# A change to a kernel

A Trainium2 kernel in raw Bass. Each change is traced through the code before it is run; then its result is given, and at the end why.

## The inputs

From the reference program:

~~~python
kernel_name = 'mk_decoder_postln_d1_seqx_r4_7a6ce6'
~~~

The reference program's inputs, by name, type and shape:

~~~text
x: float32 [4, 512, 256]
ctx_1024: float32 [4, 512, 256]
L0_attn_Wq: float32 [256, 256]
L0_attn_bq: float32 [256]
L0_attn_Wk: float32 [256, 256]
L0_attn_bk: float32 [256]
L0_attn_Wv: float32 [256, 256]
L0_attn_bv: float32 [256]
L0_attn_Wo: float32 [256, 256]
L0_attn_bo: float32 [256]
L0_xattn_Wq: float32 [256, 256]
L0_xattn_bq: float32 [256]
L0_xattn_Wk: float32 [256, 256]
L0_xattn_bk: float32 [256]
L0_xattn_Wv: float32 [256, 256]
L0_xattn_bv: float32 [256]
L0_xattn_Wo: float32 [256, 256]
L0_xattn_bo: float32 [256]
L0_ffn_gate_w: float32 [256, 8]
L0_ffn_gate_b: float32 [8]
L0_ffn_w1: float32 [8, 256, 1024]
L0_ffn_b1: float32 [8, 1024]
L0_ffn_w2: float32 [8, 1024, 256]
L0_ffn_b2: float32 [8, 256]
L0_ffn_ws1: float32 [256, 1024]
L0_ffn_bs1: float32 [1024]
L0_ffn_ws2: float32 [1024, 256]
L0_ffn_bs2: float32 [256]
~~~

## The kernel

This version passes the check below. Parts that the changes do not touch are left out, as marked.

~~~python
from contextlib import ExitStack
import concourse.bass as bass
from concourse import mybir
F = mybir.dt.float32
FR = mybir.dt.float32r
I32 = mybir.dt.int32
# ... lines 7 to 12 stand in the diff
NT = S // P
KD = D // P
E, HID = 8, 1024
NH = HID // P
HEADS, DH = 16, 16
HALF = HEADS // 2
PT_BANK = (0, 1, 4, 5)
QK_BANK = (6, 4, 7, 5)
UNITS = 16
SCALE1 = 1.0 / 16.0
# ... lines 23 to 26 left out
LOOPS = (TILES - 4) // 2
REST = 2 + 2 * LOOPS
SLOTS = TILES * P
CT = 2 * P
CHUNKS = T // CT
EARLY = 4
WARM = 24
WARM_B = 16
WARM_G = 5
WARM_E = 20
# ... lines 37 to 44 stand in the diff
          w1_d, b1T_d, w2_d, b2_d, ws1_d, bs1T_d, ws2_d, bs2_d, out_d):
    ctx = ExitStack()
    with ctx:
        def sb(name, shape, dt=F, stack=ctx):
            return stack.enter_context(nc.sbuf_tensor(name, shape, dt))
        def sem(name):
# ... lines 51 to 57 stand in the diff
        zero = sb("zero", [P, 1, 1])
        causal = sb("causal", [P, P])
        brow = sb("brow", [P, 3, D])
        bcol = sb("bcol", [P, 5, KD])
        logits = sb("logits", [P, B * NT, E])
        half_pow = sb("half_pow", [P, NT])
        stats = sb("stats", [P, NT, 6])
        mv = sb("mv", [P, 2, NT, 2])
        rstd = sb("rstd", [P, 2, NT])
        var_eps = sb("var_eps", [P, 2, NT])
# ... lines 68 to 70 left out
        pad_end = sb("pad_end", [P, TILES, 2])
        att = ExitStack()
        W_s = [sb("w1_s", [P, 4, 2, KD, D], FR, att)]
        q_stack = sb("q_stack", [P, HEADS, S], FR, att)
        W_s.append(sb("w2_s", [P, 4, 2, KD, D], FR, att))
        k_stack = sb("k_stack", [P, HEADS // 2, S], FR, att)
        a_s = sb("a_s", [P, 2, KD, S], FR, att)
        c_s = sb("c_s", [P, 2, KD, S], FR, att)
        q_s = sb("q_s", [P, KD, 2, S], FR, att)
        k_s = sb("k_s", [P, KD, 2, S], FR, att)
# ... lines 81 to 86 stand in the diff
        c_raw = sb("c_raw", [P, KD, S], F, att)
        v_wait = c_raw[:, :, :].rearrange("p k t -> p (k t)").rearrange("p (n d) -> p n d", n=NT)
        res = sb("res", [P, 2, NT, D], F, att)
        v_aug = sb("v_aug", [P, NT, HEADS, 32], F, att)
        pT = sb("pT", [P, 2, 2, 768], F, att)
        probs = pT[:, :, :, :].rearrange("p a b c -> p (a b c)")[:, 0:NT * S].rearrange(
            "p (n k) -> p n k", n=NT)
        pT_flat = pT[:, :, :, :].rearrange("p a b c -> p (a b c)")
        x2T = pT_flat[:, 0:KD * S].rearrange("p (k t) -> p k t", k=KD)
        lgT = pT_flat[:, KD * S:KD * S + P]
        raw2 = v_aug[:, :, :, :].rearrange("p a b c -> p (a b c)").rearrange(
            "p (w k n) -> p w k n", w=4, k=KD)
        attn = sb("attn", [P, NT, D], F, att)
        mx = sb("mx", [P, NT, HALF, 3], F, att)
        ncross = sb("ncross", [P, NT, HALF], F, att)
        dloc = sb("dloc", [P, 2, NT, HALF], F, att)
        wloc = sb("wloc", [P, NT, HALF], F, att)
        cw = sb("cw", [P, 4, NT, HALF], F, att)
        cmb = sb("cmb", [P, NT, HALF, DH], F, att)
        nmax = sb("nmax", [P, NT], F, att)
        den = sb("den", [P, 2, NT], F, att)
        turned = ExitStack()
        oT = sb("oT", [P, 2, 2, S], F, turned)
# ... lines 110 to 112 left out
        q1_s = sb("q1_s", [P, 2, KD, S], FR, att)
        att.close()
# ... lines 115 to 159 left out
        sb("kept", [P, EW], F, fin)
        yl = sb("yl", [P, B, NT, 2, D], F, fin)
        stats_f = sb("stats_f", [P, B, NT, 6], F, fin)
        mean_f = sb("mean_f", [P, B, NT, 2], F, fin)
        var_f, rstd_f, bias_f = (sb(n, [P, B, NT], F, fin) for n in ("var_f", "rstd_f", "bias_f"))
        fo = sb("fo", [P, B, NT, D], F, fin)
        fin.close()
        ps = ctx.enter_context(nc.psum_tensor("ps", [P, 8, 512], F))
        names = """x_in w1_in w2_in w1_hi w1_lo wvo_ps bvo_ps bvo bq_set b_in x_raw_in c_raw_in wsplit wsplit_hi consts consts2 masks xbo pad_set pad_out
          xa_hi xa_lo qk1_ps qk1_hi qk1_lo v1_ps v1_hi v1_lo s1_ps s1_max s1_exp p1_den
# ... lines 170 to 175 stand in the diff
          ws_hi ws1_lo ws2_lo sx_out sxT_ps sxT_out sx_hi sx_lo sh_ps sh_out sh_hi sh_lo sy_ps sy_out x_sum
          xT_ps xT_out meta_in h_ps h_out hT_ps hT_out y_ps y_sum y_out y_idx
          f_x f_x0 f_step f_var f_pow f_bias f_out o_sent
          """.split()
# ... lines 180 to 187 stand in the diff
            for n, (a, b) in enumerate(PARTS):
                m = nc.tensor.matmul(out, lhs(a), rhs(b), start=first and n == 0,
                                     stop=last and n == 2, skip_group_check=check)
            return m
        @block.sync
        def _(sp):
            for i in range(4):
                sp.dma_start(raw1[:, i, :, :], w_d[i].rearrange("(k p) n -> p k n", p=P)).then_inc(s["w1_in"], 16)
            sp.dma_start(x_raw[:, :, :], xT_d[:, 0:S].rearrange("(k p) t -> p k t", p=P)).then_inc(s["x_raw_in"], 16)
            sp.dma_start(bcol[:, :, :].rearrange("p i k -> p (i k)"), bcol_d).then_inc(s["b_in"], 16)
            sp.dma_start(brow[:, :, :], brow_d.partition_broadcast(P)).then_inc(s["b_in"], 16)
            sp.dma_start(gate_w[:, :, :], gate_w_d.rearrange("(k p) e -> p k e", p=P)).then_inc(s["b_in"], 16)
            sp.dma_start(gate_b[:, :], gate_b_d.rearrange("(p o) -> p o", o=1)).then_inc(s["b_in"], 16)
            for i in range(4):
                sp.dma_start(raw2[:, i, :, :], w_d[4 + i].rearrange("(k p) n -> p k n", p=P)).then_inc(s["w2_in"], 16)
            for b in range(B):
                sp.dma_start(X[:, NT * b:NT * b + NT, :],
                             x_d[b * S:(b + 1) * S, :].rearrange("(n p) d -> p n d", p=P)).then_inc(s["x_in"], 16)
            sp.dma_start(c_raw[:, :, :], cT_d[:, 0:S].rearrange("(k p) t -> p k t", p=P)).then_inc(s["c_raw_in"], 16)
            sp.wait_ge(s["pad_set"], 4)
# ... lines 208 to 233 stand in the diff
                             augT[:, :].bitcast(F)).then_inc(s["aug_in"], 16)
            def body(b, first, last):
                nb = (b + 1) % B
                if first:
                    sp.wait_ge(s["masks"], 1)
# ... lines 239 to 247 stand in the diff
                        .then_inc(s["x_raw_in"], 16)
                else:
                    sp.wait_ge(s["w1_ps"], 2 * B)
                    sp.dma_start(ws[:, 0:KD * HID].rearrange("p (k n) -> p k n", k=KD),
                                 ws1_d.rearrange("(k p) n -> p k n", p=P)).then_inc(s["ws_in"], 16)
                    sp.dma_start(ws[:, KD * HID:].rearrange("p (k n) -> p k n", k=NH),
                                 ws2_d.rearrange("(k p) n -> p k n", p=P)).then_inc(s["ws_in"], 16)
                aug_rows(b, 0)
# ... lines 256 to 272 stand in the diff
            body(B - 1, False, True)
            sp.wait_ge(s["lgT_out"], B)
            sp.wait_ge(s["x_kept"], 2 * B)
            sp.wait_ge(s["pad_out"], 32)
            sp.dma_start(b1T[:, 0:NH], bs1T_d).then_inc(s["eb_in"], 16)
            sp.dma_start(b1T[:, NH:], b1T_d).then_inc(s["eb_in"], 16)
            sp.dma_start(b2b[:, 0, :], bs2_d.partition_broadcast(P)).then_inc(s["eb_in"], 16)
            sp.dma_start(b2b[:, 1:, :], b2_d.partition_broadcast(P)).then_inc(s["eb_in"], 16)
            def load_expert(e):
# ... lines 282 to 311 left out
            for b in range(B):
                sp.dma_start(yl[:, b, :, :, :],
                             pair_out[2 * b * S:2 * (b + 1) * S, :].rearrange("(n p k) d -> p n k d", p=P, k=2))\
                    .then_inc(yl_in[b], 16)
            for b in range(B):
                sp.wait_ge(s["f_out"], b + 1)
                sp.dma_start(out_d[b * S:(b + 1) * S, :].rearrange("(n p) d -> p n d", p=P),
# ... lines 319 to 321 left out
        def _(pool):
            def split(dst, src, free, hi, lo, n):
                for sem_, value in free:
                    pool.wait_ge(s[sem_], value)
                nc.gpsimd.tensor_tensor(dst[:, 0, :, :], src[:, :, :], zero[:, :, :].broadcast_to([P, KD, S]), ALU.add)\
                    .then_inc(s[hi], 1)
                pool.wait_ge(s[hi], n + 1)
                nc.gpsimd.tensor_tensor(dst[:, 1, :, :], src[:, :, :], dst[:, 0, :, :].bitcast(F), ALU.subtract)\
                    .then_inc(s[lo], 1)
            nc.gpsimd.memset(zero[:, :, :], 0.0).then_inc(s["zeroed"], 1)
            pool.wait_ge(s["zeroed"], 1)
            split(a_s, x_raw, (("x_raw_in", 16),), "xa_hi", "xa_lo", 0)
            nc.gpsimd.memset(ident[:, :], 0.0).then_inc(s["consts"], 1)
            nc.gpsimd.memset(causal[:, :], 0.0).then_inc(s["consts"], 1)
            nc.gpsimd.memset(half_pow[:, :], -0.5).then_inc(s["consts"], 1)
            pool.wait_ge(s["consts"], 3)
            nc.gpsimd.affine_select(out=ident[:, :], in_=ident[:, :], compare_op=ALU.not_equal, fill=1.0,
                                    base=0, pattern=[[-1, P]], channel_multiplier=1).then_inc(s["consts"], 1)
            nc.gpsimd.affine_select(out=causal[:, :], in_=causal[:, :], compare_op=ALU.is_ge, fill=NEG,
                                    base=0, pattern=[[-1, P]], channel_multiplier=1).then_inc(s["consts"], 1)
# ... lines 342 to 347 stand in the diff
            pool.wait_ge(s["pad_set"], 3)
            nc.gpsimd.tensor_copy(pad_end[:, :, 0], pad_no[:, :]).then_inc(s["pad_set"], 1)
            pool.wait_ge(s["w2_in"], 16 * 4)
            for i in range(4):
                nc.gpsimd.tensor_copy(W_s[1][:, i, 0, :, :], raw2[:, i, :, :]).then_inc(s["wsplit_hi"], 1)
            for i in range(4):
                pool.wait_ge(s["wsplit_hi"], i + 1)
                nc.gpsimd.tensor_tensor(W_s[1][:, i, 1, :, :], raw2[:, i, :, :],
                                        W_s[1][:, i, 0, :, :].bitcast(F), ALU.subtract).then_inc(s["wsplit"], 1)
# ... lines 357 to 363 left out
            nc.gpsimd.memset(q_stack[:, :, :].bitcast(F), 0.0).then_inc(s["masks"], 1)
            nc.gpsimd.memset(mx[:, :, :, :], -NEG).then_inc(s["masks"], 1)
            pool.wait_ge(s["wsplit"], 4)
            nc.gpsimd.memset(v_aug[:, :, :, :], 0.0).then_inc(s["masks"], 1)
            pool.wait_ge(s["masks"], 3)
            nc.gpsimd.memset(v_aug[:, :, :, DH:DH + 1], 1.0).then_inc(s["masks"], 1)
# ... lines 370 to 376 left out
            def norm_x2(g, c):
                pool.wait_ge(s["ln_pow"], c + 1)
                rows = res[:, 1, :, :]
                nc.gpsimd.tensor_tensor(rows, rows, mv[:, 1, :, 0:1].broadcast_to([P, NT, D]), ALU.subtract)\
                    .then_inc(s["x2_sub"], 1)
                pool.wait_ge(s["x2_sub"], g + 1)
                nc.gpsimd.tensor_tensor(rows, rows, rstd[:, 1, :].unsqueeze(2).broadcast_to([P, NT, D]), ALU.mult)\
# ... lines 384 to 387 left out
            def body(b, first, last):
# ... lines 389 to 393 left out
                nc.gpsimd.tensor_tensor(v_aug[:, :, :, 0:DH], v_wait.rearrange("p n (h d) -> p n h d", d=DH),
                                        brow[:, 1:2, :].rearrange("p o (h d) -> p o h d", d=DH)
                                        .broadcast_to([P, NT, HEADS, DH]), ALU.add)\
# ... lines 397 to 412 left out
            pool.wait_ge(s["masks"], 4)
# ... lines 414 to 495 left out
        def _(act):
            def copy(out, in_, name):
                nc.scalar.activation(out, in_, ACT.Copy).then_inc(s[name], 1)
            def copy_bias(out, in_, bias, name):
                nc.scalar.activation(out, in_, ACT.Identity, bias=bias).then_inc(s[name], 1)
            def aug_rows(a, free):
# ... lines 502 to 504 left out
                copy(augT[:, :], ps[0:4 * HALF, 3, :], "augT_out")
            def glue_and_attention1(g, n, a, free):
# ... lines 507 to 515 left out
                if g is not None:
                    act.wait_ge(s["cb_out"], 2 * g + 1)
# ... lines 518 to 532 left out
                def turned(i):
                    act.wait_ge(s["pt_ps"], NT * n + i + 1)
                    at = i * (i + 1) // 2
                    copy(pT_s[:, 0, at:at + i + 1, :],
# ... lines 537 to 546 left out
            def gate_rows(g, bank):
                act.wait_ge(s["g_ps"], g + 1)
                copy(x2T, ps[:, bank:bank + 2, :], "g_out")
            def gate_logits(g, bank):
                act.wait_ge(s["lg_ps"], g + 1)
                copy_bias(lgT, ps[:, bank, 0:P], gate_b[:, 0:1], "lg_out")
            def project2(b, c, g):
                def projected(j):
                    dst, blk = (k_s, q_s)[j % 2], j // 2
                    act.wait_ge(s["qk2_ps"], 4 * b + j + 1)
                    copy_bias(dst[:, blk, 0, :], ps[:, QK_BANK[j], :], bcol[:, 4 - j % 2, blk:blk + 1], "qk2_hi")
# ... lines 558 to 561 left out
                if c is not None:
                    for away in k_away + q_away:
                        act.wait_ge(away, 16 * b)
                projected(0)
                if c is not None:
                    aug_rows(c + 1, True)
                projected(1)
                if c is not None:
                    if g is not None:
                        act.wait_ge(s["cb_out"], c)
                    local_weight(c, 0)
                if g is not None:
# ... lines 574 to 579 stand in the diff
                    copy(v_wait[:, 2 * i:2 * i + 2, :], ps[:, 6 + i, :].rearrange("p (n d) -> p n d", n=2), "v2_out")
            def half(a, c):
                if c is not None:
                    for u in range(UNITS):
                        m, i = u // 2, (u // 2) % NT
                        w = 2 * P * len(side_blocks(i))
                        bank = 2 if a is None and u % 2 else 4
                        at = 2 * UNITS * c + 2 * u
                        act.wait_ge(s["b_ps"], at + 1)
                        if m >= 2:
                            act.wait_ge(s["pv_done"], 8 * c + m - 1)
                        nc.scalar.activation(pT[:, m % 2, u % 2, 0:2 * P], ps[:, bank, 256:512], ACT.Exp, scale=SCALE2)\
                            .then_inc(s["b_exp"], 1)
                        act.wait_ge(s["b_ps"], at + 2)
                        nc.scalar.activation(pT[:, m % 2, u % 2, 2 * P:2 * P + w], ps[:, bank + 1, 0:w], ACT.Exp,
                                             scale=SCALE2).then_inc(s["b_exp"], 1)
# ... lines 596 to 601 left out
            def local_weight(c, h):
                nc.scalar.activation(wloc[:, :, :], dloc[:, h, :, :], ACT.Exp, scale=-SCALE2).then_inc(s["w_exp"], 1)
            def body(b, first, last):
# ... lines 605 to 609 left out
                else:
                    gate_rows(b - 1, 0)
                    aug_rows(2 * b + 1, True)
                    act.wait_ge(s["cb_out"], 2 * b)
# ... lines 614 to 627 left out
            def x_rows(c):
                nc.scalar.activation(xs[:, :, :], X[:, bass.ds(2 * c, 2), :], ACT.Copy).then_inc(s["sx_out"], 1)
# ... lines 630 to 664 left out
            def expert_tiles(table_expert):
# ... lines 666 to 677 left out
                def weight(t, q):
# ... lines 679 to 682 left out
                    nc.scalar.activation(yw[:, q, :], ysum[:, q, :], ACT.Copy, scale=meta[:, bass.ds(t, 1), 1])\
# ... lines 684 to 702 left out
            for b in range(B):
                act.wait_ge(s["f_bias"], b + 1)
                for n in range(NT):
                    last = nc.scalar.activation(fo[:, b, n, :], fo[:, b, n, :], ACT.Identity,
                                                scale=rstd_f[:, b, n:n + 1], bias=bias_f[:, b, n:n + 1])
                last.then_inc(s["f_out"], 1)
        @block.vector
        def _(dve):
            def lo_of(out, full, hi, name):
                nc.vector.tensor_tensor(out, full, hi.bitcast(F), ALU.subtract).then_inc(s[name], 1)
            def lo_of_bias(out, full, bias, hi, name):
                nc.vector.scalar_tensor_tensor(out=out, in0=full, scalar=bias, in1=hi.bitcast(F),
# ... lines 715 to 717 left out
            qk_hi = W_s[0][:, 0:2, 0, :, :].rearrange("p w k n -> p w (k n)")
            for i, scale in enumerate((SCALE1, 1.0)):
                nc.vector.tensor_scalar(qk_hi[:, i, :], qk[:, i, :], scale, None, ALU.mult).then_inc(s["w1_hi"], 1)
            for i, scale in enumerate((SCALE1, 1.0)):
                dve.wait_ge(s["w1_hi"], i + 1)
                nc.vector.scalar_tensor_tensor(out=W_s[0][:, i, 1, :, :].rearrange("p k n -> p (k n)"), in0=qk[:, i, :],
                                               scalar=scale, in1=qk_hi[:, i, :].bitcast(F),
                                               op0=ALU.mult, op1=ALU.subtract).then_inc(s["w1_lo"], 1)
            dve.wait_ge(s["b_in"], 64)
            nc.vector.tensor_scalar(bcol[:, 0, :], bcol[:, 0, :], SCALE1, None, ALU.mult).then_inc(s["bq_set"], 1)
            dve.wait_ge(s["wvo_ps"], 1)
            vo_hi = W_s[0][:, 2, 0, :, :].rearrange("p k n -> p (k n)")
            nc.vector.tensor_copy(vo_hi, ps[:, 0, :]).then_inc(s["w1_hi"], 1)
            dve.wait_ge(s["w1_hi"], 3)
            lo_of(W_s[0][:, 2, 1, :, :].rearrange("p k n -> p (k n)"), ps[:, 0, :], vo_hi, "w1_lo")
# ... lines 733 to 738 stand in the diff
                    last.then_inc(s["ln_step"], 1)
            def norm_var(c, slot):
                at = 3 * c
                dve.wait_ge(s["ln_step"], at + 1)
                nc.vector.memset(var_eps[:, slot, :], 0.0)
                for n in range(NT):
                    last = nc.vector.bn_aggr(mv[:, slot, n, :], stats[:, n, :])
                last.then_inc(s["ln_step"], 1)
                dve.wait_ge(s["ln_step"], at + 2)
                nc.vector.tensor_scalar(var_eps[:, slot, :], mv[:, slot, :, 1], EPS, None, ALU.add).then_inc(s["ln_step"], 1)
            def norm_x1(n, c):
                if n == 0:
                    dve.wait_ge(s["ln_pow"], c + 1)
                last = nc.vector.tensor_scalar(res[:, 0, n, :], res[:, 0, n, :], mv[:, 0, n, 0:1], rstd[:, 0, n:n + 1],
                                               ALU.subtract, ALU.mult)
# ... lines 754 to 775 left out
            def residual1(b):
                dve.wait_ge(s["p1_den"], b + 1)
                for i in range(NT):
                    if i % 2 == 0:
                        dve.wait_ge(s["w1_ps"], 2 * b + i // 2 + 1)
                    last = nc.vector.scalar_tensor_tensor(
                        out=res[:, 0, i, :], in0=ps[:, i // 2, (i % 2) * D:(i % 2 + 1) * D], scalar=den[:, 1, i:i + 1],
                        in1=X[:, bass.ds(NT * b + i, 1), :].rearrange("p o d -> p (o d)"), op0=ALU.mult, op1=ALU.add)
                last.then_inc(s["ln_res"], 1)
            def glue_and_attention1(g, n, kept):
# ... lines 786 to 810 left out
                def turned(i):
                    dve.wait_ge(s["pt_hi"], NT * n + i + 1)
                    at = i * (i + 1) // 2
                    lo_of(pT_s[:, 1, at:at + i + 1, :],
                          ps[:, PT_BANK[i], 0:(i + 1) * P].rearrange("p (j q) -> p j q", q=P),
                          pT_s[:, 0, at:at + i + 1, :], "pt_lo")
# ... lines 817 to 836 left out
            def gates(b, bank):
                dve.wait_ge(s["lgT_ps"], b + 1)
                nc.vector.tensor_copy(logits[:, bass.ts(b, NT), :],
                                      ps[:, bank, P:2 * P].rearrange("p (n e) -> p n e", e=32)[:, :, 0:E]).then_inc(s["lgT_out"], 1)
            def project2(b, g, c):
                def projected(j):
                    t, blk = (k_s, q_s)[j % 2], j // 2
                    dve.wait_ge(s["qk2_hi"], 4 * b + j + 1)
                    lo_of_bias(t[:, blk, 1, :], ps[:, QK_BANK[j], :], bcol[:, 4 - j % 2, blk:blk + 1], t[:, blk, 0, :],
                               "qk2_lo")
                dve.wait_ge(s["x1_hi"], b + 1)
                lo_of(a_s[:, 1, :, :], ps[:, 4:6, :], a_s[:, 0, :, :], "x1_lo")
                projected(0)
                projected(1)
                if c is not None:
                    if g is None:
                        dve.wait_ge(s["pad_out"], 32)
                    combine(c, 0)
                if g is not None:
# ... lines 856 to 861 stand in the diff
            def half(a, c, h, ln=None):
                if a is not None:
                    for u in range(UNITS):
                        p, n = u // NT, u % NT
                        k0, nb = max(n - 1, 0), 3 if 0 < n < NT - 1 else 2
                        r0 = k0 - n + 1
                        dve.wait_ge(s["a_ps"], UNITS * a + u + 1)
                        nc.vector.tensor_reduce(mx[:, n, 2 * p:2 * p + 2, r0:r0 + nb],
                                                ps[:, 2 * (u % 2):2 * (u % 2) + 2, 0:nb * P].rearrange("p h (b k) -> p h b k", k=P),
# ... lines 871 to 875 left out
                    at = 3 * a
# ... lines 877 to 879 left out
                    dve.wait_ge(s["a_red"], UNITS * a + UNITS)
                    nc.vector.tensor_reduce(ncross[:, :, :], mx[:, :, :, :], AX, ALU.min).then_inc(s["aug_step"], 1)
                    dve.wait_ge(s["aug_step"], at + 1)
                    nc.vector.tensor_tensor(dloc[:, h, :, :], mx[:, :, :, 1], ncross[:, :, :], ALU.subtract)
                    nc.vector.tensor_copy(by_pair(aug[:, :, 0, :]), ncross4).then_inc(s["aug_step"], 1)
                    dve.wait_ge(s["aug_step"], at + 2)
                    nc.vector.tensor_tensor(by_pair(aug[:, :, 1, :]), ncross4, by_pair(aug[:, :, 0, :]).bitcast(F), ALU.subtract)
                    nc.vector.tensor_copy(by_pair(aug[:, :, 2, :]), dloc4).then_inc(s["aug_step"], 1)
                    dve.wait_ge(s["aug_step"], at + 3)
# ... lines 889 to 894 left out
            def combine(c, h):
                def part(k, lo, hi):
                    x = ps[:, 0:NT, :].rearrange("p n (c g j d) -> p n c (g j) d", c=2, g=2, j=4)
                    return x[:, :, k, :, lo:hi]
                l_loc = part(0, DH, DH + 1).rearrange("p n j o -> p n (j o)")
                l_side = part(1, DH, DH + 1).rearrange("p n j o -> p n (j o)")
                at = 6 * c
                k = [0]
                def link(ins):
                    k[0] += 1
                    ins.then_inc(s["cb_step"], 1)
                    dve.wait_ge(s["cb_step"], at + k[0])
# ... lines 907 to 909 left out
                link(nc.vector.tensor_tensor(cw[:, 0, :, :], wloc[:, :, :], l_loc, ALU.mult))
                link(nc.vector.tensor_tensor(cw[:, 1, :, :], cw[:, 0, :, :], l_side, ALU.add))
                link(nc.vector.reciprocal(cw[:, 2, :, :], cw[:, 1, :, :]))
                link(nc.vector.tensor_tensor(cw[:, 0, :, :], wloc[:, :, :], cw[:, 2, :, :], ALU.mult))
                nc.vector.tensor_tensor(cmb[:, :, :, :], part(1, 0, DH),
                                        cw[:, 2, :, :].unsqueeze(3).broadcast_to([P, NT, HALF, DH]), ALU.mult)
                link(nc.vector.tensor_tensor(cw[:, 1, :, :], cw[:, 0, :, :], cw[:, 3, :, :], ALU.add))
                av = attn[:, :, h * P:(h + 1) * P].rearrange("p n (j d) -> p n j d", d=DH)
                link(nc.vector.tensor_tensor(av, part(0, 0, DH),
                                             cw[:, 1, :, :].unsqueeze(3).broadcast_to([P, NT, HALF, DH]), ALU.mult))
                nc.vector.tensor_tensor(av, av, cmb[:, :, :, :], ALU.add).then_inc(s["cb_out"], 1)
# ... lines 921 to 938 left out
            dve.wait_ge(s["masks"], 2)
# ... lines 940 to 986 left out
            for src, m, i, oh in ((logits, "m1", "i1", "oh1"), (R["lg2"], "m2", "i2", "oh2")):
                link(nc.vector.tensor_reduce(r1[m][:, :], src[:, :, :], AX, ALU.max))
                link(tt(R["t0"][:, :, :], src[:, :, :], bc(r1[m]), ALU.is_equal))
                link(tt(R["t0"][:, :, :], R["t0"][:, :, :], desc, ALU.mult))
                link(nc.vector.tensor_reduce(r1[i][:, :], R["t0"][:, :, :], AX, ALU.max))
                link(tt(R[oh][:, :, :], desc, bc(r1[i]), ALU.is_equal))
                if m == "m1":
                    link(nc.vector.scalar_tensor_tensor(out=R["lg2"][:, :, :], in0=R["oh1"][:, :, :], scalar=NEG,
                                                        in1=logits[:, :, :], op0=ALU.mult, op1=ALU.add))
# ... lines 996 to 1009 left out
            link(nc.vector.tensor_tensor_scan(end_e[:, :], one_e[:, :], nt_e[:, :], 0.0, ALU.mult, ALU.add))
            link(tt(beg_e[:, :], end_e[:, :], nt_e[:, :], ALU.subtract))
            link(nc.vector.tensor_scalar(beg_e[:, :], beg_e[:, :], float(P), None, ALU.mult))
# ... lines 1013 to 1015 left out
            for oh, sl in (("oh1", "s1"), ("oh2", "s2")):
                link(tt(R["t0"][:, :, :], R[oh][:, :, :], R["pos"][:, :, :], ALU.mult))
# ... lines 1018 to 1025 left out
            link(tt(r1["g2"][:, :], r1["e2"][:, :], r1["g1"][:, :], ALU.mult))
            for k, (g, sl) in enumerate((("g1", "s1"), ("g2", "s2"))):
# ... lines 1028 to 1092 left out
            def bias(b):
                dve.wait_ge(s["f_pow"], b + 1)
                nc.vector.scalar_tensor_tensor(out=bias_f[:, b, :], in0=mean_f[:, b, :, 0], scalar=-1.0,
                                               in1=rstd_f[:, b, :], op0=ALU.mult, op1=ALU.mult).then_inc(s["f_bias"], 1)
# ... lines 1097 to 1102 left out
        def _(pe):
            def keep_clock(n, w=None, bank=5):
                w = W_s[1][:, 0, 0, :, :].rearrange("p k n -> p (k n)") if w is None else w
                for _ in range(n):
                    nc.tensor.matmul(ps[:, bank, :], w[:, 0:P], w, start=True, stop=True)
            def turn(bank, src, name):
                for n in range(NT):
                    for k in range(KD):
                        m = nc.tensor.transpose(ps[:, bank + k, n * P:(n + 1) * P], src(n)[:, k * P:(k + 1) * P], ident[:, :])
# ... lines 1112 to 1114 left out
            def rows_of(bank, src, w, i, name, half=None):
                for n in range(NT) if half is None else range(2 * half, 2 * half + 2):
                    for k in range(KD):
                        m = mm3(pe, ps[:, bank + n // 2, (n % 2) * D:(n % 2 + 1) * D],
                                lambda l: src[:, l, k, n * P:(n + 1) * P], lambda l: w[:, i, l, k, :],
# ... lines 1120 to 1122 left out
            def aug_rows(a):
                pe.wait_ge(s["aug_ready"], a + 1)
                for n in range(NT):
                    m = nc.tensor.transpose(ps[0:4 * HALF, 3, n * P:(n + 1) * P],
                                            aug[:, n, :, :].rearrange("p r h -> p (r h)").bitcast(F), ident[:, :])
                m.then_inc(s["augT_ps"], 1)
            def glue_and_attention1(g, n, a, c, done):
                w = W_s[0]
# ... lines 1131 to 1154 left out
                if c is not None:
                    turn_out(c, a)
                    if n is None:
                        keep_clock(WARM)
# ... lines 1159 to 1164 left out
                if g is not None:
                    pe.wait_ge(s["cb_out"], 2 * g + 2)
# ... lines 1167 to 1171 left out
                if g is not None:
                    turn(2, lambda r: attn[:, r, :], "at_ps")
                    if n is None:
                        keep_clock(WARM // 2)
                if n is not None:
                    pe.wait_ge(s["qk1_lo"], 4 * n + 4)
                    if isinstance(n, int) and n == 0:
                        pe.wait_ge(s["consts"], 7)
# ... lines 1180 to 1186 left out
                if g is not None:
                    pe.wait_ge(s["at_lo"], g + 1)
                    rows_of(2, a_s, W_s[1], 3, "w2_ps")
                    if n is None:
                        keep_clock(WARM)
                if n is not None:
                    pe.wait_ge(s["v1_lo"], 2 * n + 2)
                    for i in range(NT):
                        pe.wait_ge(s["s1_exp"], NT * n + i + 1)
                        for j in range(i + 1):
                            m = nc.tensor.transpose(ps[:, PT_BANK[i], j * P:(j + 1) * P], probs[:, i, j * P:(j + 1) * P],
                                                    ident[:, :])
# ... lines 1199 to 1206 left out
                    if g is None:
                        keep_clock(WARM, w[:, 0, 0, :, :].rearrange("p k n -> p (k n)"))
                if g is not None and n is not None:
                    keep_clock(WARM_G)
                pe.wait_ge(s["ln_res"], done)
            def gate_logits(g, bank):
                pe.wait_ge(s["g_out"], g + 1)
                for k in range(KD):
                    for n in range(NT):
                        m = nc.tensor.matmul(ps[32 * n:32 * n + E, bank, 0:P], gate_w[:, k, :], x2T[:, k, n * P:(n + 1) * P],
                                             start=k == 0, stop=k == KD - 1, skip_group_check=True)
                m.then_inc(s["lg_ps"], 1)
            def gates(g, bank):
                pe.wait_ge(s["lg_out"], g + 1)
                nc.tensor.transpose(ps[:, bank, P:2 * P], lgT, ident[:, :]).then_inc(s["lgT_ps"], 1)
            def project2(b, c, g):
                w = W_s[1]
                def projected(j):
                    src, blk = (c_s, a_s)[j % 2], j // 2
                    for k in range(KD):
                        m = mm3(pe, ps[:, QK_BANK[j], :], lambda l: w[:, 1 - j % 2, l, k, blk * P:(blk + 1) * P],
                                lambda l: src[:, l, k, :], k == 0, k == KD - 1)
# ... lines 1229 to 1233 left out
                if g is not None:
                    pe.wait_ge(s["a_red"], UNITS * (c + 2))
# ... lines 1236 to 1243 left out
                pe.wait_ge(s["x1_lo"], b + 1)
                projected(1)
                if c is not None:
                    if g is not None:
                        pe.wait_ge(s["g_out"], g + 1)
                    turn_out(c, c + 1)
                if g is not None:
                    pe.wait_ge(s["qk2_lo"], 4 * b + 2)
                    gate_logits(g, 4)
                projected(2)
# ... lines 1254 to 1265 stand in the diff
                def pv_local(m):
                    g, i = m // NT, m % NT
                    pe.wait_ge(s["b_exp"], 2 * (UNITS * c + 2 * m + 2) - 1)
                    if i == 0 and (full or g):
                        pe.wait_ge(s["oc_out"], 2 * c + g)
                    for j in range(4):
                        nc.tensor.matmul(ps[32 * j:32 * j + 32, 6, i * P:(i + 1) * P],
                                         v_aug[:, i, hc * HALF + 4 * g + j, :],
                                         pT[:, m % 2, j // 2, (j % 2) * P:(j % 2 + 1) * P],
                                         start=True, stop=True, skip_group_check=True)
                def pv_sides(m):
                    g, i = m // NT, m % NT
                    sides = side_blocks(i)
                    pe.wait_ge(s["b_exp"], 2 * (UNITS * c + 2 * m + 2))
# ... lines 1280 to 1282 left out
                    for j in range(4):
                        out = ps[32 * j:32 * j + 32, 7, :].rearrange("p (n q) -> p n q", q=P)[:, sides[0]:sides[-1] + 1:2, :]
                        last = nc.tensor.matmul(
                            out, v_aug[:, i, hc * HALF + 4 * g + j, :],
                            pT[:, m % 2, j // 2, 2 * P + (j % 2) * w:2 * P + (j % 2 + 1) * w].rearrange("p (n q) -> p n q", q=P),
                            start=i == 0, stop=True, skip_group_check=True)
                    last.then_inc(s["pv_done"], 1)
                if c is not None:
                    pe.wait_ge(s["k_ones"], 1)
                    pe.wait_ge(s["aug_in"], 16 * (c + 1))
                for u in range(UNITS):
                    if a is not None:
# ... lines 1295 to 1303 stand in the diff
                            m = nc.tensor.matmul(ps[:, 2 * (u % 2) + j, 0:nb * P],
                                                 q_stack[0:96, ha * HALF + PAIRS * j + p, n * P:(n + 1) * P],
                                                 k_stack[0:96, ha * (HALF // 2) + p, k0 * P:(k0 + nb) * P],
                                                 start=True, stop=True)
                        m.then_inc(s["a_ps"], 1)
                    if c is not None:
                        g, i, p = u // 8, (u // 2) % NT, hc * (HALF // 2) + 2 * (u // 8) + u % 2
                        bank = 2 if a is None and u % 2 else 4
                        old = u - 1 if a is not None else u - 2
                        waits = old >= 0 or (a is not None and full)
                        if waits:
                            pe.wait_ge(s["b_exp"], 2 * (UNITS * c + old) + 1)
                        sides = side_blocks(i)
                        at = hc * HALF + p % PAIRS
                        qv = q_stack[:, at:at + PAIRS + 1:PAIRS, :]
                        nc.tensor.matmul(ps[:, bank, 256:512].rearrange("p (h q) -> p h q", h=2),
                                         k_stack[0:100, p, i * P:(i + 1) * P], qv[0:100, :, i * P:(i + 1) * P],
                                         start=True, stop=True).then_inc(s["b_ps"], 1)
                        if waits:
                            pe.wait_ge(s["b_exp"], 2 * (UNITS * c + old) + 2)
                        w = 2 * len(sides) * P
                        nc.tensor.matmul(ps[:, bank + 1, 0:w].rearrange("p (h n q) -> p h n q", h=2, q=P),
# ... lines 1326 to 1332 left out
                if c is not None:
                    pv_local(UNITS // 2 - 1)
                    pv_sides(UNITS // 2 - 1)
            def turn_out(c, a):
                pe.wait_ge(s["oc_out"], 2 * c + 2)
                pe.wait_ge(s["os_out"], 2 * c + 2)
                for n in range(NT):
                    if n == NT - 1 and a is not None:
                        pe.wait_ge(s["augT_out"], a + 1)
                    for k in range(2):
                        for g in range(2):
                            m = nc.tensor.transpose(ps[:, n, (2 * k + g) * P:(2 * k + g + 1) * P],
                                                    oT[:, g, k, n * P:(n + 1) * P], ident[:, :])
                m.then_inc(s["cb_ps"], 1)
            def body(b, first, last):
# ... lines 1348 to 1356 left out
                else:
                    pe.wait_ge(s["a_red"], UNITS * (2 * b + 2))
# ... lines 1359 to 1364 left out
                    keep_clock(WARM_B)
                    gates(b - 1, 4)
                    pe.wait_ge(s["lgT_out"], b)
                pe.wait_ge(s["cb_out"], 2 * b + 1)
# ... lines 1369 to 1380 left out
            def turn_chunk(c, first=False):
# ... lines 1382 to 1384 left out
                for k in range(KD):
                    for n in range(2):
                        m = nc.tensor.transpose(ps[:, 7, k * CT + n * P:k * CT + (n + 1) * P],
                                                xs[:, n, k * P:(k + 1) * P], ident[:, :])
                m.then_inc(s["sxT_ps"], 1)
            def shared_hidden(c, first=False):
                pe.wait_ge(s["sx_lo"], c + 1)
                for j in range(NH // 2):
                    if not first:
                        pe.wait_ge(s["sh_out"], 4 * c + j - 3)
                    for i in range(2):
                        for k in range(KD):
                            at = k * HID + (2 * j + i) * P
                            m = mm3(pe, ps[:, j, i * CT:(i + 1) * CT], lambda l: ws_s[:, l, at:at + P],
                                    lambda l: xT_s[:, l, k, :], k == 0, k == KD - 1)
                    m.then_inc(s["sh_ps"], 1)
            def shared_output(c, first=False):
                if not first:
                    pe.wait_ge(s["sy_out"], c)
                for h in range(NH):
                    if h % (NH // 2) == 0:
                        pe.wait_ge(s["sh_lo"], 2 * c + h // (NH // 2) + 1)
                    at = KD * HID + h * D
                    for n in range(2):
                        m = mm3(pe, ps[:, 4 + n, 0:D], lambda l: h_s[:, l, h, n * P:(n + 1) * P],
                                lambda l: ws_s[:, l, at:at + D], h == 0, h == NH - 1)
# ... lines 1411 to 1430 left out
            keep_clock(WARM_E, ws_s[:, 0, 0:512], 6)
# ... lines 1432 to 1435 left out
            def expert_tiles(w):
                def turn_x(t, q):
# ... lines 1438 to 1440 left out
                    for k in range(KD):
                        m = nc.tensor.transpose(ps[:, 7 * q, k * P:(k + 1) * P],
                                                xs[:, q, k * P:(k + 1) * P], ident[:, :])
# ... lines 1444 to 1459 left out
                def turn_h(t):
# ... lines 1461 to 1463 left out
                    for c in range(NH):
                        m = nc.tensor.transpose(ps[:, 4 + c // 4, (c % 4) * P:(c % 4 + 1) * P],
                                                hp[:, c * P:(c + 1) * P], ident[:, :])
# ... lines 1467 to 1519 left out
def kernel(**inputs):
# ... lines 1521 to 1527 left out
    order = np.arange(D).reshape(2, PAIRS, 2, DH).transpose(0, 2, 3, 1).reshape(D)
# ... lines 1529 to 1544 left out
    t = {n: nc.dram_tensor(f"in_{n}", arrays[f"in_{n}"].shape, F, kind="ExternalInput").ap() for n in lay}
    out = nc.dram_tensor("out", (T, D), F, kind="ExternalOutput").ap()
# ... lines 1547 to 1549 left out
    return r.results[0]["out"].reshape(B, S, D)
~~~

## The check

Each version is built for the chip and then run in the instruction-level simulator with its race detector on. The run must end, and the outputs must be finite and agree with the reference within bounds. A version can fail by a data race, a semaphore race, a deadlock, NaN or inf, wrong values, a read of memory that it has not written, or a refusal by the build. The simulator fills memory that was never written with NaN and refuses most reads of bytes that still belong to an earlier tile.

## Change 1, to the kernel above

~~~diff
--- before.py
+++ after.py
@@ -7,6 +7,7 @@
 ACT = mybir.ActivationFunctionType
 ALU = mybir.AluOpType
 AX = mybir.AxisListType.X
+AXY = mybir.AxisListType.XY
 P = 128
 B, S, D = 4, 512, 256
 T = B * S
@@ -37,8 +38,9 @@
 ROW = D + 2
 PARTS = ((0, 0), (0, 1), (1, 0))
 PAIRS = HALF // 2
-STACK_DMAS = 3 + 2 * 3
+KEY_DMAS = 3
 LATE_DMAS = 2 * 3
+STACK = 96
 def side_blocks(i):
     return [n for n in (i - 1, i + 1) if 0 <= n < NT]
 def build(nc, x_d, xT_d, cT_d, w_d, brow_d, bcol_d, gate_w_d, gate_b_d,
@@ -51,7 +53,7 @@
             return ctx.enter_context(nc.semaphore(name))
         slot_rows = nc.dram_tensor("slot_rows", (SLOTS, ROW), F, kind="Internal").ap()
         k_rows = nc.dram_tensor("k_rows", (2, 2, P, S), F, kind="Internal").ap()
-        q_rows = nc.dram_tensor("q_rows", (2, 2, P, S), F, kind="Internal").ap()
+        q_rows = nc.dram_tensor("q_rows", (2, P, S), F, kind="Internal").ap()
         pair_out = nc.dram_tensor("pair_out", (2 * T + SLOTS, D), F, kind="Internal").ap()
         X = sb("X", [P, B * NT, D])
         ident = sb("ident", [P, P])
@@ -81,6 +83,8 @@
         v_s = sb("v_s", [P, 2, NT, D], FR, att)
         pT_s = sb("pT_s", [P, 2, NT * (NT + 1) // 2, P], FR, att)
         mask_s = sb("mask_s", [P, 2, P], FR, att)
+        sel = W_s[0][:, 3, :, :, :].rearrange("p l k n -> p (l k n)")[:, 0:PAIRS * 160].rearrange("p (g c) -> p g c", g=PAIRS)
+        parity = sb("parity", [P, 2], F, att)
         aug = sb("aug", [P, NT, 4, HALF], FR, att)
         augT = sb("augT", [4 * HALF, S], FR, att)
         x_raw = sb("x_raw", [P, KD, S], F, att)
@@ -170,6 +174,7 @@
           pt_ps pt_hi pt_lo w1_ps ln_res ln_step ln_pow x1_out x2_sub x2_out x_kept zeroed k_ones
           x1_ps x1_hi x1_lo ctx_hi ctx_lo qk2_ps qk2_hi qk2_lo aug_in v_set
           a_ps a_red aug_step aug_ready augT_ps augT_out b_ps b_exp pv_done oc_out os_out
+          sel_set parity_set sel_ps sel_act sel_dve
           cb_ps w_exp cb_step cb_out v2_ps v2_out at_ps at_hi at_lo w2_ps
           g_ps g_out lg_ps lg_out lgT_ps lgT_out
           ws_in we_in eb_in r_step r_exp r_exp_in r_ps table_ready slots_ready
@@ -180,8 +185,10 @@
         s = {n: sem("s_" + n) for n in names}
         xs_in, yw_sent, st_step, st_sent = ([sem(f"s_{n}{q}") for q in range(2)]
                                             for n in ("xs_in", "yw_sent", "st_step", "st_sent"))
-        k_away, q_away = ([sem(f"s_{n}_away{h}_{part}") for h in range(2) for part in ("hi", "lo")] for n in "kq")
-        stacked, stacked_late = ([sem(f"s_{n}{h}") for h in range(2)] for n in ("stacked", "stacked_late"))
+        k_away = [sem(f"s_k_away{h}_{part}") for h in range(2) for part in ("hi", "lo")]
+        q_away = [sem(f"s_q_away_{part}") for part in ("hi", "lo")]
+        stacked = [sem(f"s_stacked{h}") for h in range(2)]
+        stacked_late = sem("s_stacked_late")
         yl_in = [sem(f"s_yl_in{b}") for b in range(B)]
         block = ctx.enter_context(nc.Block())
         def mm3(pe, out, lhs, rhs, first=True, last=True, check=False):
@@ -208,26 +215,30 @@
             sp.dma_start(slot_rows[:, 0:D].rearrange("(i p) d -> p i d", p=P),
                          attn[:, 0:1, :].broadcast_to([P, TILES, D])).then_inc(s["pad_out"], 16)
             sp.dma_start(slot_rows[:, D:].rearrange("(i p) d -> p i d", p=P), pad_end[:, :, :]).then_inc(s["pad_out"], 16)
-            def rows_away(b, h, rows, src, away, j):
+            def keys_away(b, h):
                 for part, ready in enumerate(("qk2_hi", "qk2_lo")):
-                    sp.wait_ge(s[ready], 4 * b + 2 * h + j)
-                    sp.dma_start(rows[h, part], src[:, h, part, :].bitcast(F)).then_inc(away[2 * h + part], 16)
+                    sp.wait_ge(s[ready], 4 * b + 2 * h + 1)
+                    sp.dma_start(k_rows[h, part], k_s[:, h, part, :].bitcast(F)).then_inc(k_away[2 * h + part], 16)
+            def queries_away(b):
+                for part, ready in enumerate(("qk2_hi", "qk2_lo")):
+                    sp.wait_ge(s[ready], 4 * b + 4)
+                    sp.dma_start(q_rows[part], q_s[:, 1, part, :].bitcast(F)).then_inc(q_away[part], 16)
             def stack_keys(b, h):
                 for part, secs in ((0, (0, 2)), (1, (1,))):
                     sp.wait_ge(k_away[2 * h + part], 16 * b + 16)
                     for sec in secs:
                         sp.dma_start(k_stack[32 * sec:32 * sec + 32, h * PAIRS:(h + 1) * PAIRS, :].bitcast(F),
                                      k_rows[h, part].rearrange("(r g) t -> r g t", g=PAIRS)).then_inc(stacked[h], 16)
-            def stack_queries(b, h):
-                for part_done, g0 in ((stacked, 0), (stacked_late, PAIRS // 2)):
+            def stack_queries(b):
+                for part_done, g0 in ((stacked[1], 0), (stacked_late, PAIRS // 2)):
                     for part, secs in ((0, (0, 1)), (1, (2,))):
-                        sp.wait_ge(q_away[2 * h + part], 16 * b + 16)
+                        sp.wait_ge(q_away[part], 16 * b + 16)
                         for sec in secs:
                             for par in range(2):
-                                r, at = 32 * sec + 16 * par, h * HALF + PAIRS * par + g0
+                                r, at = 32 * sec + 16 * par, HALF + PAIRS * par + g0
                                 sp.dma_start(q_stack[r:r + 16, at:at + PAIRS // 2, :].bitcast(F),
-                                             q_rows[h, part].rearrange("(a r g) t -> a r g t", a=2, g=PAIRS)
-                                             [par][:, g0:g0 + PAIRS // 2, :]).then_inc(part_done[h], 16)
+                                             q_rows[part].rearrange("(a r g) t -> a r g t", a=2, g=PAIRS)
+                                             [par][:, g0:g0 + PAIRS // 2, :]).then_inc(part_done, 16)
             def aug_rows(b, h):
                 sp.wait_ge(s["augT_out"], 2 * b + h + 1)
                 sp.dma_start(q_stack[96:100, h * HALF:(h + 1) * HALF, :].bitcast(F),
@@ -239,9 +250,8 @@
                 else:
                     sp.wait_ge(s["b_ps"], 2 * UNITS * (2 * b - 1))
                 stack_keys(b, 0)
-                stack_queries(b, 0)
-                rows_away(b, 1, k_rows, k_s, k_away, 1)
-                rows_away(b, 1, q_rows, q_s, q_away, 2)
+                keys_away(b, 1)
+                queries_away(b)
                 if not last:
                     sp.wait_ge(s["xa_lo"], b + 1)
                     sp.dma_start(x_raw[:, :, :], xT_d[:, bass.ts(nb, S)].rearrange("(k p) t -> p k t", p=P))\
@@ -256,17 +266,14 @@
                 if not first:
                     sp.wait_ge(s["b_ps"], 2 * UNITS * (2 * b))
                 stack_keys(b, 1)
-                stack_queries(b, 1)
+                stack_queries(b)
                 if not last:
                     sp.wait_ge(s["v_set"], b + 1)
                     sp.dma_start(c_raw[:, :, :], cT_d[:, bass.ts(nb, S)].rearrange("(k p) t -> p k t", p=P))\
                         .then_inc(s["c_raw_in"], 16)
-                    rows_away(b + 1, 0, k_rows, k_s, k_away, 1)
+                    keys_away(b + 1, 0)
                 aug_rows(b, 1)
-                if not last:
-                    rows_away(b + 1, 0, q_rows, q_s, q_away, 2)
-            rows_away(0, 0, k_rows, k_s, k_away, 1)
-            rows_away(0, 0, q_rows, q_s, q_away, 2)
+            keys_away(0, 0)
             body(0, True, False)
             with sp.Fori(1, B - 1) as b:
                 body(b, False, False)
@@ -342,6 +349,11 @@
             pool.wait_ge(s["consts"], 5)
             nc.gpsimd.tensor_copy(mask_s[:, 0, :], ident[:, :]).then_inc(s["consts"], 1)
             nc.gpsimd.tensor_copy(mask_s[:, 1, :], causal[:, :]).then_inc(s["consts"], 1)
+            nc.gpsimd.memset(sel.bitcast(F), 0.0).then_inc(s["sel_set"], 1)
+            pool.wait_ge(s["sel_set"], 1)
+            for at in (0, 32, 128):
+                nc.gpsimd.tensor_copy(sel[:, :, at:at + 32], ident[:, :].rearrange("p (c g) -> p g c", g=PAIRS))\
+                    .then_inc(s["sel_set"], 1)
             nc.gpsimd.memset(attn[:, 0, :], 0.0).then_inc(s["pad_set"], 1)
             nc.gpsimd.memset(pad_end[:, :, :], 0.0).then_inc(s["pad_set"], 1)
             nc.gpsimd.iota(pad_no[:, :], pattern=[[P, TILES]], base=2 * T, channel_multiplier=1).then_inc(s["pad_set"], 1)
@@ -574,6 +586,15 @@
                     gate_logits(g, 4)
                 projected(2)
                 projected(3)
+                if c is None:
+                    act.wait_ge(s["parity_set"], 1)
+                    act.wait_ge(s["masks"], 1)
+                for p in (0, 2):
+                    act.wait_ge(s["sel_ps"], PAIRS * b + p + 1)
+                    for par in range(2):
+                        last = nc.scalar.activation(q_stack[0:STACK, PAIRS * par + p, :], ps[0:STACK, p, :], ACT.Copy,
+                                                    scale=parity[0:STACK, par:par + 1])
+                    last.then_inc(s["sel_act"], 1)
                 act.wait_ge(s["ctx_lo"], b + 1)
                 for i in range(2):
                     act.wait_ge(s["v2_ps"], 2 * b + i + 1)
@@ -733,6 +754,9 @@
             dve.wait_ge(s["bvo_ps"], 1)
             nc.vector.tensor_tensor(brow[:, 0, :], ps[:, 1, 0:D], brow[:, 0, :], ALU.add).then_inc(s["bvo"], 1)
             nc.vector.memset(k_stack[96:P, :, :].bitcast(F), 1.0).then_inc(s["k_ones"], 1)
+            dve.wait_ge(s["consts"], 5)
+            nc.vector.tensor_reduce(parity[:, :], ident[:, :].rearrange("p (k a r) -> p a k r", a=2, r=DH), AXY, ALU.max)\
+                .then_inc(s["parity_set"], 1)
             def norm_stat(n, slot, c=None):
                 last = nc.vector.bn_stats(stats[:, n, :], res[:, slot, n, :])
                 if c is not None:
@@ -856,6 +880,15 @@
                     gates(g, 4)
                 projected(2)
                 projected(3)
+                if c is None:
+                    dve.wait_ge(s["parity_set"], 1)
+                    dve.wait_ge(s["masks"], 1)
+                for p in (1, 3):
+                    dve.wait_ge(s["sel_ps"], PAIRS * b + p + 1)
+                    for par in range(2):
+                        last = nc.vector.tensor_scalar(q_stack[0:STACK, PAIRS * par + p, :], ps[0:STACK, p, :],
+                                                       parity[0:STACK, par:par + 1], None, ALU.mult)
+                    last.then_inc(s["sel_dve"], 1)
             def out_cross(c, g):
                 dve.wait_ge(s["pv_done"], 8 * c + 4 * g + 4)
                 nc.vector.tensor_copy(oT[:, g, 1, :], ps[:, 7, :]).then_inc(s["os_out"], 1)
@@ -1254,12 +1287,23 @@
                 if g is not None:
                     gates(g, 4)
                 projected(3)
+                if c is None:
+                    pe.wait_ge(s["sel_set"], 4)
+                    pe.wait_ge(s["masks"], 1)
+                else:
+                    pe.wait_ge(s["cb_out"], c + 1)
+                pe.wait_ge(s["qk2_lo"], 4 * b + 2)
+                for p in range(PAIRS):
+                    for l in range(2):
+                        m = nc.tensor.matmul(ps[0:STACK, p, :], sel[:, p, 64 * l:64 * l + STACK], q_s[:, 0, l, :],
+                                             start=l == 0, stop=l == 1)
+                    m.then_inc(s["sel_ps"], 1)
                 for i in range(2):
                     pe.wait_ge(s["qk2_lo"], 4 * b + 1 + 2 * i)
                     rows_of(6, c_s, w, 2, "v2_ps", i)
+                pe.wait_ge(s["qk2_lo"], 4 * b + 4)
                 if c is None:
-                    keep_clock(WARM, bank=0)
-                pe.wait_ge(s["qk2_lo"], 4 * b + 4)
+                    keep_clock(WARM, bank=5)
                 if g is not None:
                     pe.wait_ge(s["lgT_out"], g + 1)
             def half(b, a, c, ha, hc, full, v2=None):
@@ -1295,9 +1339,11 @@
                         p, n = u // NT, u % NT
                         k0, nb = max(n - 1, 0), 3 if 0 < n < NT - 1 else 2
                         if u == 0:
-                            pe.wait_ge(stacked[ha], 16 * STACK_DMAS * (b + 1))
-                        if u == UNITS // 2:
-                            pe.wait_ge(stacked_late[ha], 16 * LATE_DMAS * (b + 1))
+                            pe.wait_ge(stacked[ha], 16 * (KEY_DMAS + (LATE_DMAS if ha else 0)) * (b + 1))
+                        if ha and u == UNITS // 2:
+                            pe.wait_ge(stacked_late, 16 * LATE_DMAS * (b + 1))
+                        if not ha and n == 0:
+                            pe.wait_ge(s[("sel_act", "sel_dve")[p % 2]], 2 * b + p // 2 + 1)
                         if u >= 2:
                             pe.wait_ge(s["a_red"], UNITS * a + u - 1)
                         for j in range(2):
~~~

### Trace

1. The diff, hunk by hunk.
   - `AXY` names a two-axis reduction. `KEY_DMAS = 3` replaces `STACK_DMAS = 9`, and `STACK = 96` is new.
   - `q_rows` loses its half dimension and serves half 1 only.
   - `sel` is a view of `W_s[0][:, 3]`; `parity` is a new [P, 2] tile.
   - New semaphores are `sel_set parity_set sel_ps sel_act sel_dve`. `q_away` shrinks to two and `stacked_late` to one.
   - SP: `rows_away` becomes `keys_away` and `queries_away`. `stack_queries(b)` fills slots 8..15 only.
   - Pool builds `sel`. DVE builds `parity`.
   - ACT and DVE, at the end of `project2`, copy PSUM banks 0..3 into `q_stack[0:96, 0..7]`.
   - PE, in `project2`, writes banks 0..3 with selection matmuls. The clock-keeping bank moves from 0 to 5, behind the `qk2_lo` wait.
   - PE, in `half`, gets new `stacked` counts and waits on `sel_act`/`sel_dve`.

2. Selection algebra. `sel` is [P, 4, 160], 640 of the 1024 elements in slot 3. Columns 0:32, 32:64 and 128:160 receive `ident` as `p (c g) -> p g c`, so entry (p, g, c) is 1 where p = 4c+g. For l=0 the window 0:96 is ident, ident, zero. For l=1 the window 64:160 is zero, zero, ident. Rows 0:64 therefore take the hi part and rows 64:96 the lo part, as the old `secs` (0,1) and (2) did. The old row 32·sec+16·par+r held feature 64·par+4r+g. With c = 16·par+r, 4c+g is the same feature. The layout agrees.

3. Parity. `ident` viewed as `p a k r` with a=2, r=16, k=4, reduced over k and r, gives 1 where (p//16)%2 = a. Slot 4·par+p keeps only its own 16-row groups, the others multiplied to zero, which is what the memset left there before. `dve.wait_ge(s["consts"], 5)` covers both `affine_select` writes, and Pool reaches them without needing DVE. The [96,1] scalar operands for ACT and DVE are legal, and fp32-size outputs go to SBUF.

4. Is `sel` written before use? The memset raises `sel_set` to 1, three copies raise it to 4, and PE waits for 4 in the first trip. Printed uses of `W_s[0]` writes are indices 0, 1 and 2. Any use of index 3 would be in lines left out.

5. SP counts. `stack_keys` issues three DMAs per half, and `stack_queries` six per group. `stacked[0]` grows 48 per batch, `stacked[1]` 144, `stacked_late` 96. The waits are 16·3·(b+1), 16·9·(b+1) and 16·6·(b+1). These match. `keys_away(b, h)` waits 4b+2h+1: j=0 gives 4b+1, j=2 gives 4b+3. `queries_away` waits 4b+4, which is j=3. The ACT wait `act.wait_ge(away, 16 * b)` still fits, one increment per batch for each remaining semaphore. SP now waits for less than before `aug_rows(b, 1)`, so no cycle opens there.

6. Is `q_s[:, 0, :, :]` ready? j=1 writes q block 0, and `pe.wait_ge(s["qk2_lo"], 4 * b + 2)` covers lo and hence hi. Reuse in batch b+1 follows a later `qk2_ps`, and matmuls complete in program order, as the Trainium skill states for TensorE.

7. Are `q_stack` slots 0..7 free when overwritten? Their last readers are matmuls of c=2b-2 in `half`, issued before `turn_out(c, ...)`. The writers wait for `sel_ps`, incremented by later matmuls on PE, so the reads are over. Rows 96:100, written by DMA from `augT`, lie outside 0:96. The first trip waits `masks` 1 after the Pool memset.

8. Are banks 0..3 free when the selection begins? With c set, `turn_out` filled them and `combine(c, 0)` reads `ps[:, 0:NT, :]`, ending in `cb_out` c+1. PE waits exactly that. With c None, `ln_res` at the end of the glue covers banks 0 and 1; whether banks 2 and 3 are used there rests partly on lines left out.

9. Who reads banks 0..3 after the selection, and when does PE write them next? ACT reads banks 0 and 2, `for p in (0, 2)`; DVE reads 1 and 3, `for p in (1, 3)`. `half` then writes `ps[:, 2 * (u % 2) + j, 0:nb * P]`.
   - u=0 (p=0, n=0): banks 0 and 1. Waits: `stacked[0]`, then `sel_act` ≥ 2b+1. That closes bank 0 only. Bank 1 is read by DVE, whose signal is `sel_dve`, first awaited at u=4 (p=1, n=0).
   - u=1 (p=0, n=1): banks 2 and 3. n is not 0, so no sel wait. Bank 2 needs `sel_act` 2b+2, awaited only at u=8. Bank 3 needs `sel_dve` 2b+2, awaited only at u=12.
   - u=2: `a_red` ≥ 16a+1. DVE raises it in `half`, after its selection copies, so from here on DVE is ordered.

10. Can an earlier wait order DVE's read of bank 1 with the write at u=0? After the selection PE waits `qk2_lo` 4b+1, 4b+3 and 4b+4. DVE raises 4b+4 in `projected(3)`, which comes before its loop over p in (1, 3). `lgT_out` g+1 comes from `gates(g, 4)`, earlier still. `stacked[0]` counts key DMAs, which wait on `k_away`, from j=0. `k_ones` and `aug_in` for the old c are older. The `keep_clock(WARM, bank=5)` burst takes time but orders nothing. The call site in `body` is partly left out, but the completion signals of these reads are the new `sel_act` and `sel_dve`, and the diff adds waits on them only in `half`. An unseen PE wait on some other later DVE increment cannot be excluded, though the first DVE increment after the copies is `a_red`, which needs u=0 to run.

11. What does it amount to? PE writes bank 1 over partitions 0..127 while DVE may be running two `tensor_scalar` reads of `ps[0:96, 1, :]`. By the Trainium skill's PSUM page, a TensorE write and a VectorE read on one bank and quadrant collide and are not arbitrated. Bank 3 with DVE and bank 2 with ACT stand the same way at u=1. An ACT signal through `v2_out` would help bank 2 only.

12. Remaining places. `keep_clock` in bank 5 follows `qk2_lo` 4b+4, so j=3's reads of bank 5 are finished by DVE and, through `qk2_hi`, by ACT. The later sel waits for p=1..3 fit the `q_stack` data: slots p and 4+p are both written before the increment.

13. Weighing. The index algebra, counts and data waits hold. The sel waits guard the `q_stack` slots but not all the PSUM banks that u=0 and u=1 overwrite. That lack of order exists in every batch, the first included, and a race detector should meet it in the first `half`. Wrong values would be only a consequence on some schedules. The forecast is a data race on PSUM bank 1, then banks 2 and 3.

Verdict before the run: it fails with a data race (chance of passing: 13 in 100).

### Result

The version failed with a data race.

~~~text
PsumBankConflict: PSUM bank conflict (core 0): PE WRITE(ps) and the earlier DVE READ(ps) both use PSUM bank 1, partitions 0-31, and nothing orders them: the earlier instruction is DVE instruction #50 and engine PE is only synchronized with DVE instructions through #48.
Prior Instruction I-2413 : DVE TensorScalarPtr out=[dt.float32r@q_stack_set+2560:[[8192, 96], [1, 512]]] in=[dt.float32@ps_set+512:[[4096, 96], [1, 512]], dt.float32@parity_set+1:[[2, 96], [1, 1]]] op0=AluOpType.mult reverse0=False op1=AluOpType.bypass reverse1=False apply_transpose=False is_tensor_scalar_addr=False is_scalar_tensor_tensor=False is_tensor_tensor_scan=False negate_second_output=False  update:S[s_sel_dve]++1
Current Instruction I-3934 :  PE Matmult out=[dt.float32@ps_set+512:[[4096, 128], [1, 256]]] in=[dt.float32r@k_stack_set:[[4096, 96], [1, 256]], dt.float32r@q_stack_set+2048:[[8192, 96], [1, 128]]] start_tensor_calc=True stop_tensor_calc=True tile_size=(128, 128) tile_position=(0, 0)  update:S[s_a_ps]++1
~~~

## Trying a fix

Steps 9 and 11 found it: I-3934, PE's `a_ps` matmul at u=0, writes bank 1 while DVE #50 (I-2413, slot 5) may read it; PE knows DVE only through #48. Both signals must precede u=0, and their second counts u=1, for banks 2 and 3.

~~~diff
--- before.py
+++ after.py
@@ -1343,6 +1343,7 @@
                         if ha and u == UNITS // 2:
                             pe.wait_ge(stacked_late, 16 * LATE_DMAS * (b + 1))
-                        if not ha and n == 0:
-                            pe.wait_ge(s[("sel_act", "sel_dve")[p % 2]], 2 * b + p // 2 + 1)
+                        if not ha and u < 2:
+                            pe.wait_ge(s["sel_act"], 2 * b + u + 1)
+                            pe.wait_ge(s["sel_dve"], 2 * b + u + 1)
                         if u >= 2:
                             pe.wait_ge(s["a_red"], UNITS * a + u - 1)
~~~

At u=0 both counts 2b+1 close banks 0 and 1; at u=1 both counts 2b+2 close banks 2 and 3. All `q_stack` slots are then ready before u=4, so the later waits are not needed. The copies need only `sel_ps`, raised earlier, so no cycle is expected. The remaining risk is a fault in later batches or in left-out lines that the first conflict hid, such as another user of slot 3 of `W_s[0]`. Chance of passing: 85 in 100.

The patched version failed with a data race.

~~~text
RaceCondition: Single-core race (core 0)
WRITE(ws) without proper synchronization with prior op READ(w1_s) which is PE instruction #1651, but this WRITE is only synchronized with PE instructions through #1650. The current op is SDMA packets on HWDGE queue of SP (qSPDynamicHW) engines 0,1,2,3,4,5,6,7,8,9,10,11,12,13,14,15 (#114 on engine 0).
Prior Instruction I-5495 :  PE Matmult wait:S[s_qk2_lo]>=R[PE_tmp_4995] out=[dt.float32@ps_set:[[4096, 96], [1, 512]]] in=[dt.float32r@q_s_set:[[2048, 128], [1, 512]], dt.float32r@w1_s_set+3072:[[4096, 128], [1, 96]]] start_tensor_calc=True stop_tensor_calc=False tile_size=(128, 128) tile_position=(0, 0) 
[cut]
~~~

### A second try, on top of the first

The bank conflict no longer shows; another fault that it hid now does. I-5495, PE instruction #1651, is the first selection matmul of a trip: it reads `w1_s` from element 3072, slot 3 or `sel`, into `[4096, 96]` of bank 0. SP's DMA into `ws` is ordered with PE only through #1650. The message is cut after the prior instruction. Only `body(B - 1, False, True)` loads `ws`, and its wait is `w1_ps` at 2 * B, the last use of `W_s[0]` before the change. The new `sel` matmuls of `project2` come later, so these bytes are still needed. SP has to wait for `sel_ps` at PAIRS * B, four increments for each of B batches. One wait ahead of both `ws` loads covers them whatever their split over `w1_s`; moving `sel` would need space.

~~~diff
--- before.py
+++ after.py
@@ -259,4 +259,5 @@
                 else:
                     sp.wait_ge(s["w1_ps"], 2 * B)
+                    sp.wait_ge(s["sel_ps"], PAIRS * B)
                     sp.dma_start(ws[:, 0:KD * HID].rearrange("p (k n) -> p k n", k=KD),
                                  ws1_d.rearrange("(k p) n -> p k n", p=P)).then_inc(s["ws_in"], 16)
~~~

The last trip brings `sel_ps` to exactly 16, and PE completes matmuls in order, so every read of `sel` ends before the load. A cycle is unlikely: PE reaches the selection through `cb_out` and `qk2_lo`, which need nothing that SP issues after this point, and SP has already waited `qk2_lo` 4b+4. The remaining risk is a later tile in left-out lines laid over `parity` or `q_s`. Chance of passing: 82 in 100.

The patched version passed the check.

The pass, in simulation and not on a chip, confirms both causes. The patch cures: PE follows the bank reads, and SP follows the reads of `sel`. The new SP wait stands before both `ws` loads, and perhaps needlessly before one: which of them covers `sel` depends on allocation lines left out. "The copies need only `sel_ps`" is false: the first trip also needs `parity_set` and `masks`. "the last use of `W_s[0]`" was a guess at left-out lines.

## Why change 1 failed

Before the change ACT and DVE made no such late reads of banks 0 to 3: `q_stack` slots 0..7 were filled by DMA, and `W_s[0]` had no selection matmuls reading it.

Two rules decide the case. By the Trainium skill's PSUM page, a TensorE write and a VectorE read on one bank and quadrant are not arbitrated. On the chip such a collision raises an error and the reader mostly gets wrong data.

The second run adds that a DMA over bytes which an engine reads has to wait for that engine's last reader. `w1_ps` at 2 * B counts matmuls that come before the last trip's selection, so it does not cover the reads of `sel`. Neither does SP's earlier wait for `qk2_lo` 4b+4, since it counts projections that PE issues before the selection. The race report itself shows that `ws` reuses those bytes.

The trace in hindsight. Steps 9 and 10 decided it, and they hold: the waits at u=0 were tabulated by bank, then the other PE waits were tried as an ordering for DVE's read.

The first result settles step 10's doubt about an unseen wait: none orders the pair. Banks 2 and 3 at u=1 were not reported; the patched version guards them too. Step 8 for c None rested partly on left-out lines, as it said.

Step 4 asked who writes `sel` first, and not what later overwrites it. Step 13's "data waits hold" therefore claimed too much: the failing version loads `ws` with no wait that covers the last reads of `sel`. The first conflict hid this until the second run, and the patched version adds the wait.

To carry over. When a change gives PSUM banks a new reader on another engine, list each later TensorE write into those banks and quadrants and find a wait that orders it after the read, on the reader's signal or on one that follows it; a wait placed for the SBUF data the reader produces may come several matmuls too late. Do the same for a new reader of an SBUF tile: find what next overwrites its bytes, and check that a wait there orders it after the new last reader.
